# A change to a kernel

A Trainium2 kernel in raw Bass for eight cores. Each change is traced through the code before it is run; then its result is given, and at the end why.

## The inputs

From the reference program:

~~~python
kernel_name = 'mk_dlrm_tower_d1_rec_r8_030a97'
~~~

The reference program's inputs, by name, type and shape, before any split over the cores:

~~~text
dense_ctx: float32 [2048, 16]
ids: int32 [2048, 40]
tbl_0: float32 [12500, 32]
tbl_1: float32 [1250, 32]
tbl_2: float32 [12500, 32]
tbl_3: float32 [125000, 32]
tbl_4: float32 [1000, 32]
tbl_5: float32 [1250, 32]
tbl_6: float32 [12500, 32]
tbl_7: float32 [1250, 32]
tbl_8: float32 [125000, 32]
tbl_9: float32 [1000, 32]
tbl_10: float32 [1000, 32]
tbl_11: float32 [12500, 32]
tbl_12: float32 [1250, 32]
tbl_13: float32 [12500, 32]
tbl_14: float32 [1000, 32]
tbl_15: float32 [1250, 32]
tbl_16: float32 [1000, 32]
tbl_17: float32 [125000, 32]
tbl_18: float32 [12500, 32]
tbl_19: float32 [12500, 32]
tbl_20: float32 [12500, 32]
tbl_21: float32 [1250, 32]
tbl_22: float32 [12500, 32]
tbl_23: float32 [1000, 32]
tbl_24: float32 [1250, 32]
tbl_25: float32 [1250, 32]
tbl_26: float32 [1250, 32]
tbl_27: float32 [1000, 32]
tbl_28: float32 [12500, 32]
tbl_29: float32 [12500, 32]
tbl_30: float32 [12500, 32]
tbl_31: float32 [12500, 32]
tbl_32: float32 [1000, 32]
tbl_33: float32 [1000, 32]
tbl_34: float32 [12500, 32]
tbl_35: float32 [1000, 32]
tbl_36: float32 [12500, 32]
tbl_37: float32 [1250, 32]
tbl_38: float32 [1000, 32]
tbl_39: float32 [1000, 32]
W_top1: float32 [796, 512]
b_top1: float32 [512]
W_top2: float32 [512, 256]
b_top2: float32 [256]
W_top3: float32 [256, 1]
L0_rec_bilinear_matrices: float32 [780, 32, 32]
~~~

## The kernel

This version passes the check below. Parts that the changes do not touch are left out, as marked.

~~~python
from contextlib import ExitStack
import numpy as np
import concourse.bass as bass
from concourse import mybir
F32 = mybir.dt.float32
F32R = mybir.dt.float32r
I32 = mybir.dt.int32
ALU = mybir.AluOpType
ACT = mybir.ActivationFunctionType
AX = mybir.AxisListType
CORES = 8
NF = 40
E = 32
BATCH = 2048
B = BATCH // CORES
P = 128
TILES = B // P
NPAIR = NF * (NF - 1) // 2
DENSE = 16
H1, H2 = 512, 256
DIN = NPAIR + DENSE
BANK = 512
RUN = BANK // E
FAST = 256
M1, M2 = H1 // P, H2 // P
QUADS = P // E
DRING = 3
SRING = 3
TRING = 3
GMAX = 4
STACKS = 4
GROUPS = [(f, 4) for f in range(NF - 4, 0, -4)] + [(2, 2), (0, 2)]
NG = len(GROUPS)
CHUNKS = (16 * E,) * 5 + (64 * E, 51 * E)
NSEL = 5
UNIT = 2 * CHUNKS[0]
UNITS = NSEL * QUADS * CHUNKS[0] // UNIT
CUTS = 4
PIECES = [(c, n * x // cuts, n * (x + 1) // cuts)
          for c, n in enumerate(CHUNKS) for cuts in [1 if c < NSEL else CUTS] for x in range(cuts)]
NP = len(PIECES)
MLP = [("zt", 0)] + [("h1", m) for m in range(M1)] + [("h2", 0), ("y", 0)]
NMLP = len(MLP)
class Region:
    def __init__(self, b, j0=0, nj=0):
        self.b, self.j0, self.nj = b, j0, nj
        self.tail = b is None
        self.ii = [NF - 1] if self.tail else [2 * b, 2 * b + 1]
        self.n = NF // 2 if self.tail else 2 * nj
        self.kind = None
        self.z = self.w = None
        self.block = None
        self.off = None
    def runs(self):
        if self.tail:
            runs = [(NF - 1, a, min(RUN, self.n - a)) for a in range(0, self.n, RUN)]
        else:
            runs = [(i, x * self.nj, self.nj) for x, i in enumerate(self.ii)]
        return [(i, a * E, max(nj * E, FAST)) for i, a, nj in runs]
    def pairs(self):
        if self.tail:
            return [(NF - 1, j) for j in range(0, NF, 2)]
        return [(i, self.j0 + x + k) for x, i in enumerate(self.ii) for k in range(self.nj)]
class Plan:
    D_RUNS = (12, 15, 29, 31, 32)
    TAIL_AT = -11
    LATE_D = 2
    LOAD_AFTER = (-1, 0, -1, -1, 0, 1, -1, 0)
    TWO_SLOTS = 7
    POOL_BLK = (2, 3, 4)
    POOL_LEFT = (16, 16, 16)
    DVE_BLK = (0,)
    ACT_D = ((2,), (1, 2))
    ACT_PAIRS = 3
    URGENT = {"hi_w": -27.5, "lo_w": -11, "unit": 15, "save": 18, "hi": -7, "lo": 0, "tr": -34.5, "stack": -24,
              "mult": 28, "reduce": -36.5, "step": 0.5, "sum": 2, "bsum": -21, "mlp": 18.5, "mlp_save": -1,
              "pre": 13.5, "asum": -2}
    URGENT_LAST = {"hi_w": 32.5, "lo_w": -1, "unit": -5.5, "save": -22, "hi": -23.5, "lo": 2, "tr": -15,
                   "stack": -27.5, "mult": 8.5, "reduce": -4, "step": 2, "sum": 1, "bsum": -21, "mlp": 1,
                   "mlp_save": 6.5, "pre": -11.5, "asum": 3}
    NUDGE = {"step 62": -18, "sum 8 3": 15, "mlp 5 0": 12, "reduce 38": 12, "stack 1 6": 6, "hi 1 9": -6,
             "step 65": 6, "step 59": -3, "sum 7 14": -12, "sum 1 15": 6, "mult 53": -12, "lo_w 7": 6, "sum 3 16": -3}
    LOOK = 220
    ACT_FIXED, DVE_FIXED, SIGNAL, PASS = 60, 69, 350, 100
    GATHER_AT, GATHER = 7250, 1040
    LOAD_AT, LOAD = 4700, 730
    COPY_AT, COPY, COPY_AHEAD = 4510, 740, -11
    ACT_SUM = 214
    WARM = 34000
    def __init__(self):
        steps, run = [], 0
        blk, room = 0, P
        self.blk_n = [0]
# ... lines 94 to 119 left out
        r.kind = "D"
        steps.insert(len(steps) + self.TAIL_AT, r)
        self.steps = steps
        self.ns = ns = len(steps)
        self.end = TILES * ns
        self.nblk = len(self.blk_n)
        self.blk_z = [sum(self.blk_n[:k]) for k in range(self.nblk)]
        self.blk_first = [min(s for s, r in enumerate(steps) if r.block == k) for k in range(self.nblk)]
        self.blk_last = [max(s for s, r in enumerate(steps) if r.block == k) for k in range(self.nblk)]
        self.blk_steps = [[s for s, r in enumerate(steps) if r.block == k] for k in range(self.nblk)]
# ... lines 130 to 133 left out
        self.act_no = {g: x + 1 for x, g in enumerate(
            t * ns + self.d_steps[d] for t in range(TILES) for d in sorted(self.ACT_D[t]))}
        self.red_no = {g: x + 1 for x, g in enumerate(
            g for g in range(self.end) if (steps[g % ns].kind == "D" and g not in self.act_no) or
            (g >= (TILES - 1) * ns and steps[g % ns].block in self.DVE_BLK))}
        z = self.zd = sum(self.blk_n)
        late = self.d_steps[self.nd - self.LATE_D:]
        for s in self.d_steps:
# ... lines 142 to 160 left out
        self.rows = [None] * DIN
# ... lines 162 to 180 left out
            self.w_need.append([what for _, _, what in self.pieces[seen:need]])
            seen = max(seen, need)
        assert seen == len(self.pieces)
        of = {i: q for q, (f, n) in enumerate(GROUPS) for i in range(f, f + n)}
        self.x_need = [max(of[i] for i in r.ii) for r in steps]
        self.x_first = [min(s for s, r in enumerate(steps) if not r.tail and any(of[i] == q for i in r.ii))
                        for q in range(NG)]
        self.x_last = [max(s for s, r in enumerate(steps) if any(of[i] == q for i in r.ii)) for q in range(NG)]
        self.load_first = {}
        for q in range(NG):
            uses = [s for s, r in enumerate(steps) if any(of[j] == q for _, j in r.pairs())]
            self.load_first.setdefault(min(uses), []).append(q)
        self.rows_left = [E] * (TILES * self.nblk)
        for b, left in zip(self.POOL_BLK, self.POOL_LEFT):
            self.rows_left[self.nblk + b] = left
        for b in self.DVE_BLK:
            self.rows_left[(TILES - 1) * self.nblk + b] = 1
        counts = {"zt": self.kz, "h1": self.kc, "h2": M1 * M2, "y": M2}
        self.mlp_count = [counts[what] for what, _ in MLP]
        self.plan_orders()
    def plan_orders(self):
        steps, ns, nblk, end = self.steps, self.ns, self.nblk, self.end
        U = self.URGENT
        def gathered(t, q):
            f, n = GROUPS[q]
            return self.GATHER_AT + self.GATHER * (t * NF + NF - f)
# ... lines 207 to 212 left out
        done = {}
        copied = {}
        def when(what):
            kind = what[0]
            if kind == "gathered":
                return gathered(*what[1:])
            if kind == "loaded":
                return loaded[what[1]]
            if kind == "copied":
                c, q = what[1:]
                if c not in copied:
                    x = [when(("lo_w", x)) for x in range(NP) if PIECES[x][0] == c]
                    if c > NSEL:
                        x += [when(("copied", c - 1, QUADS - 1)), when(("unit", UNITS - 1))]
                    if None in x:
                        return None
                    copied[c] = max(x) + self.COPY_AT
                return copied[c] + self.COPY * CHUNKS[c] / CHUNKS[NSEL] * QUADS * (q + 1)
            if kind == "added":
                if what not in done:
                    g = what[1]
                    x = [when(("mult", g))]
                    y = [z for z in self.pool_steps if z < g]
                    if y:
                        x.append(when(("added", y[-1])))
                    if None in x:
                        return None
                    done[what] = max(x + [gathered(TILES - 1, NG - 1) - 1500]) + 150 + 2.1 * E // 2 * steps[g % ns].n
                return done[what]
            return done.get(what)
        self.pool_steps = [(TILES - 1) * ns + s for b in self.POOL_BLK for s in self.blk_steps[b]]
        def act(n):
            return n / 1.2 + self.ACT_FIXED
        def dve(n):
            return n / 0.96 + self.DVE_FIXED
# ... lines 248 to 251 left out
        kinds = {}
        def add(kind, what, engines, waits, urgency, t=0):
            lead = (self.URGENT_LAST if t else U)[kind] + self.NUDGE.get(" ".join(map(str, what)), 0)
            kinds.setdefault(kind, []).append((what, engines, waits, urgency + lead))
        for x, (c, lo, hi) in enumerate(PIECES):
            add("hi_w", ("hi_w", x), {"act": act(hi - lo) + 40}, [("loaded", x)], need_w[x])
# ... lines 258 to 261 left out
        for t in range(TILES):
            for q, (f, n) in enumerate(GROUPS):
                g, k = t * ns + self.x_first[q], t * NG + q
                old = [("tr",) + divmod(k - SRING, NG)] if k >= SRING else []
                add("hi", ("hi", t, q), {"act": act(n * E) + 40}, [("gathered", t, q)] + old, g, t)
                add("lo", ("lo", t, q), {"dve": dve(n * E)}, [("hi", t, q)], g, t)
                free = [("unit", UNITS - 1)] if f < 2 * QUADS and not t else []
                if t and q:
                    free.append(("step", self.x_last[q]))
                add("tr", ("tr", t, q), {"pe": n // 2 * self.PASS}, [("lo", t, q)] + free, g, t)
                add("stack", ("stack", t, q), {"act": 4 * act(n // 2 * P)}, [("tr", t, q)], g, t)
        def summed(g):
            if g not in self.act_no:
                return ("reduce", g)
            n = steps[g % ns].n
            return ("asum", g, (n - 1) // self.ACT_PAIRS * self.ACT_PAIRS)
        for g in range(end):
            t, s = divmod(g, ns)
            r = steps[s]
            waits = [("stack", t, self.x_need[s])]
            if t == 0:
                waits += [("save",) + w[1:] if w[0] == "unit" else ("copied",) + w[1:] for w in self.w_need[s]]
            add("step", ("step", g), {"pe": sum(c for _, _, c in r.runs()) / 2.4}, waits, g, t)
            waits = [("step", g)]
            if r.kind == "D":
                d = t * self.nd + self.d_index[s] - DRING
                if d >= 0:
                    waits.append(summed(d // self.nd * ns + self.d_steps[d % self.nd]))
                else:
                    waits += [("lo_w", x) for x in range(NSEL)]
            elif s == self.blk_first[r.block]:
                k = t * nblk + r.block
                if k == 1:
                    waits.append(("copied", NSEL, QUADS - 1))
                elif k > 1:
                    waits.append(("sum", k - 2, self.rows_left[k - 2] - 1))
            add("mult", ("mult", g), {"dve": dve(r.n * E)}, waits, g, t)
            if g in self.act_no:
                for x in range(0, r.n, self.ACT_PAIRS):
                    add("asum", ("asum", g, x), {"act": self.ACT_SUM * min(self.ACT_PAIRS, r.n - x)}, [("mult", g)], g, t)
            if g in self.red_no:
                add("reduce", ("reduce", g), {"dve": dve(r.n * E)}, [("mult", g)], g, t)
        for k in range(TILES * nblk - 1):
            t, b = divmod(k, nblk)
            rows = self.rows_left[k]
            by = (k + 2) // nblk * ns + self.blk_first[(k + 2) % nblk] if k + 2 < TILES * nblk else end
            for e in range(rows):
                last = t * ns + self.blk_last[b]
                by_whom = "reduce" if last in self.red_no else "added" if rows < E else "mult"
                waits = [(by_whom, last), ("bsum", k - 1)][:1 + (k > 0)] if e == 0 else []
                add("sum", ("sum", k, e), {"pe": self.PASS}, waits,
                    last + 2 + (by - last - 2) * (e + 1) / rows, t)
            add("bsum", ("bsum", k), {"act": act(P)}, [("sum", k, rows - 1)], by, t)
        for x, (what, m) in enumerate(MLP):
            g = ns + U["mlp"] * (x + 1) / len(MLP)
            for c in range(self.mlp_count[x]):
                waits = []
                if c == 0:
                    waits = [("mlp_save", x - 1)] if x else []
                    if what == "zt":
                        waits += [summed(s) for s in self.d_steps]
                    if what == "h1":
                        waits += [("bsum", nblk - 1)]
                add("mlp", ("mlp", x, c), {"pe": self.PASS * (1 if what == "zt" else 2)}, waits, g - U["mlp"])
            add("mlp_save", ("mlp_save", x), {"act": act(P) * (M2 if what in ("zt", "h2") else 1)},
                [("mlp", x, self.mlp_count[x] - 1)], g)
        for c in range(nblk - 1):
            add("pre", ("pre", c), {"pe": 2 * M1 * self.PASS}, [("bsum", (TILES - 1) * nblk + c)], end + c)
        free = {"act": 4700, "dve": 1000, "pe": 5000}
        self.order = {e: [] for e in free}
        self.slot, self.before = {}, {}
# ... lines 333 to 337 left out
        def slot_of(what):
            best = None
            for x in slots:
                t = 0 if used[x] is None else when(("save" if used[x][0] == "unit" else "mult", used[x][1]))
                if t is not None and (best is None or t < best[0]):
                    best = (t, x)
            return best
# ... lines 345 to 403 left out
def build_tower(nc, args, out, plan):
    steps, ns, nd, nblk = plan.steps, plan.ns, plan.nd, plan.nblk
    kc, kz = plan.kc, plan.kz
    ndmax = max(r.n for r in steps if r.kind == "D")
    tables = [args[f"tbl_{f}"] for f in range(NF)]
    ids, dense = args["ids"], args["dense_ctx"]
    out_rows = out.rearrange("(t b) o -> t (o b)", b=P)
    last = TILES - 1
    with ExitStack() as ctx:
        def sb(name, shape, dt=F32):
            return ctx.enter_context(nc.sbuf_tensor(name, shape, dt))
        def psum(name, shape, dt=F32):
            return ctx.enter_context(nc.psum_tensor(name, shape, dt))
        def sem(name):
            return ctx.enter_context(nc.semaphore(name))
        w_stack = sb("w_stack", [P, NPAIR * E], F32R)
        x_stack = sb("x_stack", [P, (NF + GMAX) * P], F32R)
        prod_blk = [sb(f"prod_blk{k}", [P, E * P]) for k in range(2)]
        prod_d = sb("prod_d", [P, DRING, ndmax * E])
        emb = [sb(f"emb{t}", [P, NF * E]) for t in range(TILES)]
        split = sb("split", [P, SRING, GMAX, 2, E])
        idx = [sb(f"idx{t}", [P, NF], I32) for t in range(TILES)]
        z = [sb(f"z{t}", [P, plan.nz]) for t in range(TILES)]
        zt = [sb(f"zt{t}", [P, kc, P]) for t in range(TILES)]
# ... lines 428 to 435 left out
        ident = sb("ident", [P, P])
        t_ps = psum("t_ps", [P, TRING, 2 * BANK])
        side_ps = psum("side_ps", [P, BANK])
        sum_ps = psum("sum_ps", [P, BANK])[:, 0:P]
# ... lines 440 to 443 left out
        piece_split = [sem(f"piece_split{x}") for x in range(NP)]
# ... lines 445 to 450 left out
        idx_in = [sem(f"idx_in{t}") for t in range(TILES)]
        dense_in = sem("dense_in")
        gathered = [[[sem(f"gathered{t}_{q}_{h}") for h in range(2)] for q in range(NG)] for t in range(TILES)]
        hi_done = sem("hi_done")
        lo_done = sem("lo_done")
        stack_tr = sem("stack_tr")
        stack_ready = sem("stack_ready")
        t_ready = sem("t_ready")
        prod_done = sem("prod_done")
        dsum_done = sem("dsum_done")
# ... lines 461 to 470 left out
        h2_end_act = sem("h2_end_act")
        h2_end_dve = sem("h2_end_dve")
        act_summed = sem("act_summed")
        pool_added = sem("pool_added")
        pool_summed = sem("pool_summed")
        y_end_done = sem("y_end_done")
        y_end_saved = sem("y_end_saved")
        y_stored = sem("y_stored")
# ... lines 479 to 491 left out
            raw.append(a[:, 0:n])
            lo_part.append(a[:, 0:n].bitcast(F32R))
            hi_part.append(a[:, n:2 * n].bitcast(F32R))
        sel = x_stack[:, 0:2 * QUADS * P].rearrange("p (q h m) -> p q h m", h=2, m=P)
        def rows_of(t, q):
            f, n = GROUPS[q]
            return emb[t][:, f * E:(f + n) * E].rearrange("p (f e) -> p f e", e=E)
        def split_of(t, q):
            return split[:, (t * NG + q) % SRING, 0:GROUPS[q][1], :, :]
        def pairs_of(r, t, slot):
            if r.tail:
                xj = emb[t][:, :].rearrange("p (b two e) -> p b two e", two=2, e=E)[:, :, 0, :]
                return t_ps[:, slot, 0:r.n * E].rearrange("p (n e) -> p n e", e=E), xj
            w = emb[t][:, r.j0 * E:(r.j0 + r.nj) * E]
            xj = bass.AP(w.tensor, w.offset, [list(w.ap[0]), [E, 2], [E, r.nj], [1, E]])
            tv = t_ps[:, slot, :].rearrange("p (two n e) -> p two n e", two=2, e=E)
            return tv[:, :, 0:r.nj, :], xj
        def blk_view(k):
            return prod_blk[k % 2][:, :].rearrange("p (e n) -> p e n", n=P)
        def blk_z(k):
            b = k - last * nblk
            return emb[0][:, b * P:b * P + plan.blk_n[b]]
        def x_col(i, t):
            return (i + (GMAX if i >= NF - GMAX and t == 1 else 0)) * P
        h1_end = [t_ps[:, plan.free_slot, x * BANK:x * BANK + M1 // 2 * P] for x in range(2)]
        busy = [x for x in range(TRING) if x != plan.free_slot]
        h2_end = [t_ps[:, busy[0], x * BANK:x * BANK + P] for x in range(M2)]
        y_end = t_ps[0:1, busy[1], 0:P]
        block = ctx.enter_context(nc.Block())
        @block.sync
        def _(sp):
            def load_piece(x):
                c, a, b = PIECES[x]
                sp.dma_start(raw[c][:, a:b], args[f"w_chunk{c}"][:, a:b]).then_inc(piece_in[x], 16)
            def copy_chunk(c):
                for x, (of, _, _) in enumerate(PIECES):
                    if of == c:
                        sp.wait_ge(piece_split[x], 1)
                n = CHUNKS[c]
                for q in range(QUADS):
                    col = plan.chunk_at[c] + q * n
                    for quad in range(QUADS):
                        part = hi_part[c] if quad < QUADS // 2 else lo_part[c]
                        sp.dma_start(w_stack[quad * E:(quad + 1) * E, col:col + n].bitcast(F32),
                                     part[q * E:(q + 1) * E, :].bitcast(F32)).then_inc(copied[c][q], 16)
            sp.dma_start(idx[0][:, :], ids[0:P, :]).then_inc(idx_in[0], 16)
            for x in range(NSEL):
                load_piece(x)
            sp.dma_start(idx[1][:, :], ids[P:2 * P, :]).then_inc(idx_in[1], 16)
            for x in range(NSEL, NP):
                q = plan.LOAD_AFTER[x - NSEL]
                if q >= 0:
                    for h in range(2):
                        sp.wait_ge(gathered[0][q][h], 16 * GROUPS[q][1] // 2)
                load_piece(x)
            copy_chunk(NSEL)
            sp.wait_ge(unit_made, UNITS)
            copy_chunk(NSEL + 1)
            zc = plan.z_dense - plan.zd
            for t in range(TILES):
                sp.dma_start(z[t][:, zc:zc + DENSE], dense[t * P:(t + 1) * P, :]).then_inc(dense_in, 16)
            for q in range(QUADS):
                sp.wait_ge(copied[NSEL + 1][q], 16 * QUADS)
            for c, (a, m) in enumerate(plan.kchunks):
                sp.dma_start(w1[0:m, c, :], args["w1"][a:a + m, :]).then_inc(w1_in, 16)
            sp.dma_start(w2[:, :, :], args["W_top2"].rearrange("(k p) n -> p k n", p=P)).then_inc(consts_in, 16)
            sp.dma_start(w3[:, :], args["w3"]).then_inc(consts_in, 16)
            sp.dma_start(b1[:, :], args["b1"]).then_inc(consts_in, 16)
            sp.dma_start(b2[:, :], args["b2"]).then_inc(consts_in, 16)
        @block.gpsimd
        def _(pool):
            for t in range(TILES):
                pool.wait_ge(idx_in[t], 16)
                if t == last:
                    for c in range(NSEL):
                        pool.wait_ge(piece_split[c], 1)
                for q, (f0, n) in enumerate(GROUPS):
                    for x, f in enumerate(range(f0 + n - 1, f0 - 1, -1)):
                        if x >= 2:
                            pool.wait_ge(gathered[t][q][x % 2], 16 * (x // 2))
                        elif t or q:
                            before_t, before_q = (t, q - 1) if q else (t - 1, NG - 1)
                            pool.wait_ge(gathered[before_t][before_q][x], 16 * GROUPS[before_q][1] // 2)
                        pool.indirect_dma_start(
                            out=emb[t][:, f * E:(f + 1) * E], out_offset=None, in_=tables[f],
                            in_offset=bass.IndirectOffsetOnAxis(ap=idx[t][:, f:f + 1], axis=0),
                        ).then_inc(gathered[t][q][x % 2], 16)
            adds = 0
            for b, left in zip(plan.POOL_BLK, plan.POOL_LEFT):
                blk = blk_view(last * nblk + b)
                for x in range(0, len(plan.blk_steps[b]), 2):
                    some = plan.blk_steps[b][x:x + 2]
                    h, mine = E // 2, {}
                    while h >= left:
                        for s in some:
                            a, n = steps[s].off, steps[s].n
                            if h == E // 2:
                                pool.wait_ge(prod_done, last * ns + s + 1)
                            else:
                                pool.wait_ge(pool_added, mine[s])
                            m = pool.tensor_tensor(blk[:, 0:h, a:a + n], blk[:, 0:h, a:a + n],
                                                   blk[:, h:2 * h, a:a + n], ALU.add)
                            if h == left:
                                m.then_inc(pool_summed, 1)
                            else:
                                m.then_inc(pool_added, 1)
                                adds += 1
                                mine[s] = adds
                        h //= 2
        @block.scalar
        def _(act):
            act.dma_start(ident[:, :], args["ident"]).then_inc(ident_in, 16)
            act.wait_ge(ident_in, 16)
            act.wait_ge(sel_zero, 1)
# ... lines 606 to 675 left out
            def save_z(c):
                rows = plan.kchunks[c][1]
                act.wait_ge(z_end_tr, c - nblk + 1)
                act.copy(zt[last][0:rows, c, :],
                         side_ps[0:rows, (c - nblk) * P:(c - nblk + 1) * P]).then_inc(z_end_saved, 1)
# ... lines 681 to 691 left out
            act.wait_ge(y_end_done, 1)
            act.copy(y_row[last][:, :], y_end).then_inc(y_end_saved, 1)
            act.wait_ge(y_end_saved, 1)
            act.dma_start(out_rows[last:last + 1, :], y_row[last][:, :]).then_inc(y_stored, 16)
            act.wait_ge(y_stored, 16 * TILES)
        @block.vector
        def _(dve):
            dve.memset(sel.bitcast(F32), 0.0).then_inc(sel_zero, 1)
            def reduce(g):
                t, b = divmod(g, ns)
                r = steps[b]
                dve.wait_ge(prod_done, g + 1)
                if r.kind == "P":
                    k = t * nblk + r.block
                    part = prod_blk[k % 2][:, r.off * E:(r.off + r.n) * E].rearrange("p (n e) -> p n e", e=E)
                    dve.tensor_reduce(blk_z(k)[:, r.off:r.off + r.n], part, AX.X, ALU.add).then_inc(dsum_done, 1)
                    return
                k = plan.d_index[b]
                dve.tensor_reduce(z[t][:, r.z - plan.zd:r.z - plan.zd + r.n],
                                  prod_d[:, (t * nd + k) % DRING, 0:r.n * E].rearrange("p (n e) -> p n e", e=E),
                                  AX.X, ALU.add).then_inc(dsum_done, 1)
            for what, *n in plan.order["dve"]:
                if what == "lo_w":
# ... lines 715 to 717 left out
                    dve.tensor_tensor(lo_part[c][:, a:b], raw[c][:, a:b], hi_part[c][:, a:b].bitcast(F32),
                                      ALU.subtract).then_inc(piece_split[x], 1)
                elif what == "save":
                    u, = n
                    dve.wait_ge(unit_made, u + 1)
                    dve.tensor_copy(w_stack[:, u * UNIT:(u + 1) * UNIT],
                                    t_ps[:, plan.slot["unit", u], 0:UNIT]).then_inc(unit_saved[u], 1)
                elif what == "lo":
                    t, q = n
                    for h in range(2):
                        dve.wait_ge(gathered[t][q][h], 16 * GROUPS[q][1] // 2)
                    dve.wait_ge(hi_done, t * NG + q + 1)
                    part = split_of(t, q)
                    dve.tensor_tensor(part[:, :, 1, :], rows_of(t, q), part[:, :, 0, :],
# ... lines 732 to 734 left out
                else:
                    g, = n
                    t, s = divmod(g, ns)
                    r = steps[s]
                    for q in plan.load_first.get(s, []):
                        for h in range(2):
                            dve.wait_ge(gathered[t][q][h], 16 * GROUPS[q][1] // 2)
                    dve.wait_ge(t_ready, g + 1)
                    tv, xj = pairs_of(r, t, plan.slot["step", g])
                    if r.kind == "P":
                        k = t * nblk + r.block
                        if s == plan.blk_first[r.block]:
                            if k == 1:
                                for q in range(QUADS):
                                    dve.wait_ge(copied[NSEL][q], 16 * QUADS)
                            elif k > 1:
                                dve.wait_ge(bsum_done, k - 1)
                        if g in plan.red_no:
                            dst = prod_blk[k % 2][:, r.off * E:(r.off + r.n) * E].rearrange(
                                "p (two n e) -> p two n e", two=2, e=E)
                        else:
                            dst = blk_view(k)[:, :, r.off:r.off + r.n].rearrange("p e (two n) -> p two n e", two=2)
                    else:
                        k = t * nd + plan.d_index[s]
                        if k == 0:
                            for c in range(NSEL):
                                dve.wait_ge(piece_split[c], 1)
                        if k >= DRING:
                            before, d = divmod(k - DRING, nd)
                            before = before * ns + plan.d_steps[d]
                            if before in plan.act_no:
                                dve.wait_ge(act_summed, plan.act_no[before])
                            else:
                                dve.wait_ge(dsum_done, plan.red_no[before])
                        dst = prod_d[:, k % DRING, 0:r.n * E]
                        if r.tail:
                            dst = dst.rearrange("p (n e) -> p n e", e=E)
                        else:
                            dst = dst.rearrange("p (two n e) -> p two n e", two=2, e=E)
                    dve.tensor_tensor(dst, tv, xj, ALU.mult).then_inc(prod_done, 1)
            dve.wait_ge(h1_end_done, 2)
            for m in range(M1 // 2, M1):
                dve.tensor_scalar(h1t[:, m, :], h1_end[1][:, (m - M1 // 2) * P:(m - M1 // 2 + 1) * P],
                                  b1[:, m:m + 1], 0.0, ALU.add, ALU.max).then_inc(h1_end_dve, 1)
            dve.wait_ge(h2_end_done, 2)
            dve.tensor_scalar(h2t[:, 1, :], h2_end[1], b2[:, 1:2], 0.0, ALU.add, ALU.max).then_inc(h2_end_dve, 1)
        @block.tensor
        def _(pe):
            pe.wait_ge(ident_in, 16)
            def sum_block(k, lo, hi):
                n = plan.blk_n[k % nblk]
                left = plan.rows_left[k]
                done = k // nblk * ns + plan.blk_last[k % nblk]
                if lo == 0:
                    if done in plan.red_no:
                        pe.wait_ge(dsum_done, plan.red_no[done])
                    elif left < E:
                        pe.wait_ge(pool_summed, sum(len(plan.blk_steps[x]) for x in plan.POOL_BLK if x <= k - nblk))
                    pe.wait_ge(prod_done, done + 1)
                    if k:
                        pe.wait_ge(bsum_saved, k)
                for e in range(lo, hi):
                    part = blk_z(k) if done in plan.red_no else blk_view(k)[:, e, 0:n]
                    m = pe.matmul(sum_ps[0:n, :], part, ident[:, :],
                                  start=(e == 0), stop=(e == left - 1), is_transpose=True)
                if hi == left:
                    m.then_inc(bsum_done, 1)
            def layer1_end(x, c):
                n = plan.kchunks[c][1]
                first, stop = x * M1 // 2, (x + 1) * M1 // 2
                for m in range(first, stop):
                    i = pe.matmul(h1_end[x][:, (m - first) * P:(m - first + 1) * P], w1[0:n, c, m * P:(m + 1) * P],
                                  zt[last][0:n, c, :], start=(c == 0 and m == first),
                                  stop=(c == kc - 1 and m == stop - 1))
                return i
            def wait_slot(what):
                if plan.before[what]:
                    kind, n = plan.before[what]
                    if kind == "unit":
                        pe.wait_ge(unit_saved[n], 1)
                    else:
                        pe.wait_ge(prod_done, n + 1)
            pe.wait_ge(sel_ready, 2)
            groups = stages = 0
            for what, *n in plan.order["pe"]:
# ... lines 820 to 898 left out
                else:
                    c, = n
                    pe.wait_ge(prod_done, plan.free_after + 1)
                    pe.wait_ge(bsum_saved, last * nblk + c + 1)
                    for x in range(2):
                        layer1_end(x, c)
            def turn_z(c):
                a, n = plan.kchunks[c]
                pe.matmul(side_ps[0:n, (c - nblk) * P:(c - nblk + 1) * P], z[last][:, a - plan.zd:a - plan.zd + n],
                          ident[:, :], start=True, stop=True, is_transpose=True).then_inc(z_end_tr, 1)
            pe.wait_ge(mlp_saved, NMLP)
            pe.wait_ge(stack_ready, STACKS * TILES * NG)
            pe.wait_ge(dsum_done, sum(y < last * ns + plan.d_steps[nd - plan.LATE_D] for y in plan.red_no))
            if plan.act_no:
                pe.wait_ge(act_summed, len(plan.act_no))
            turn_z(nblk)
            sum_block(TILES * nblk - 1, 0, plan.rows_left[TILES * nblk - 1])
            pe.wait_ge(z_end_saved, 1)
            for x in range(2):
                layer1_end(x, nblk)
            pe.wait_ge(dsum_done, plan.red_no[last * ns + plan.d_steps[nd - 1]])
            turn_z(nblk + 1)
            pe.wait_ge(bsum_saved, TILES * nblk)
            for x in range(2):
                layer1_end(x, nblk - 1)
            pe.wait_ge(z_end_saved, 2)
            for x in range(2):
                layer1_end(x, nblk + 1).then_inc(h1_end_done, 1)
            pe.wait_ge(prod_done, TILES * ns)
            for k in range(M1):
                if k < M1 // 2:
# ... lines 930 to 941 left out
def kernel(**inputs):
    from concourse import bacc
    from concourse.bass_utils import run_bass_kernel_spmd
    plan = Plan()
    def number(i, j):
        i, j = min(i, j), max(i, j)
        return i * (2 * NF - i - 1) // 2 + (j - i - 1)
    w_bil = np.asarray(inputs["L0_rec_bilinear_matrices"])[[number(*p) for p in plan.w_pairs]]
    swapped = np.array([i > j for i, j in plan.w_pairs])
    w_bil[swapped] = w_bil[swapped].transpose(0, 2, 1)
    w_bil = w_bil.transpose(1, 0, 2).reshape(E, NPAIR * E)
    w1_rows = [NPAIR + k - plan.z_dense if r is None else number(*r) for k, r in enumerate(plan.rows)]
    host = {
        "dense_ctx": np.asarray(inputs["dense_ctx"]),
        "ids": np.asarray(inputs["ids"]),
# ... lines 957 to 971 left out
    for name, a in host.items():
# ... lines 973 to 975 left out
        args[name] = nc.dram_tensor(f"in_{name}", shape, mybir.dt.from_np(a.dtype), kind="ExternalInput").ap()
    out = nc.dram_tensor("out_y", (B, 1), F32, kind="ExternalOutput").ap()
# ... lines 978 to 980 left out
        mine = dict(shared)
# ... lines 982 to 987 left out
~~~

## The check

Each version is built for the chip and then run in the instruction-level simulator with its race detector on. The run must end, and the outputs must be finite and agree with the reference within bounds. A version can fail by a data race, a semaphore race, a deadlock, NaN or inf, wrong values, a read of memory that it has not written, or a refusal by the build. The simulator fills memory that was never written with NaN and refuses most reads of bytes that still belong to an earlier tile.

## Change 1, to the kernel above

~~~diff
--- before.py
+++ after.py
@@ -28,6 +28,8 @@
 SRING = 3
 TRING = 3
 GMAX = 4
+AHEAD = 2
+XRING = 5
 STACKS = 4
 GROUPS = [(f, 4) for f in range(NF - 4, 0, -4)] + [(2, 2), (0, 2)]
 NG = len(GROUPS)
@@ -67,9 +69,6 @@
     LATE_D = 2
     LOAD_AFTER = (-1, 0, -1, -1, 0, 1, -1, 0)
     TWO_SLOTS = 7
-    POOL_BLK = (2, 3, 4)
-    POOL_LEFT = (16, 16, 16)
-    DVE_BLK = (0,)
     ACT_D = ((2,), (1, 2))
     ACT_PAIRS = 3
     URGENT = {"hi_w": -27.5, "lo_w": -11, "unit": 15, "save": 18, "hi": -7, "lo": 0, "tr": -34.5, "stack": -24,
@@ -78,11 +77,10 @@
     URGENT_LAST = {"hi_w": 32.5, "lo_w": -1, "unit": -5.5, "save": -22, "hi": -23.5, "lo": 2, "tr": -15,
                    "stack": -27.5, "mult": 8.5, "reduce": -4, "step": 2, "sum": 1, "bsum": -21, "mlp": 1,
                    "mlp_save": 6.5, "pre": -11.5, "asum": 3}
-    NUDGE = {"step 62": -18, "sum 8 3": 15, "mlp 5 0": 12, "reduce 38": 12, "stack 1 6": 6, "hi 1 9": -6,
-             "step 65": 6, "step 59": -3, "sum 7 14": -12, "sum 1 15": 6, "mult 53": -12, "lo_w 7": 6, "sum 3 16": -3}
+    NUDGE = {}
     LOOK = 220
     ACT_FIXED, DVE_FIXED, SIGNAL, PASS = 60, 69, 350, 100
-    GATHER_AT, GATHER = 7250, 1040
+    GATHER_AT, GATHER = 6500, 1600
     LOAD_AT, LOAD = 4700, 730
     COPY_AT, COPY, COPY_AHEAD = 4510, 740, -11
     ACT_SUM = 214
@@ -134,8 +132,7 @@
         self.act_no = {g: x + 1 for x, g in enumerate(
             t * ns + self.d_steps[d] for t in range(TILES) for d in sorted(self.ACT_D[t]))}
         self.red_no = {g: x + 1 for x, g in enumerate(
-            g for g in range(self.end) if (steps[g % ns].kind == "D" and g not in self.act_no) or
-            (g >= (TILES - 1) * ns and steps[g % ns].block in self.DVE_BLK))}
+            g for g in range(self.end) if steps[g % ns].kind == "D" and g not in self.act_no)}
         z = self.zd = sum(self.blk_n)
         late = self.d_steps[self.nd - self.LATE_D:]
         for s in self.d_steps:
@@ -181,7 +178,7 @@
             self.w_need.append([what for _, _, what in self.pieces[seen:need]])
             seen = max(seen, need)
         assert seen == len(self.pieces)
-        of = {i: q for q, (f, n) in enumerate(GROUPS) for i in range(f, f + n)}
+        self.group_of = of = {i: q for q, (f, n) in enumerate(GROUPS) for i in range(f, f + n)}
         self.x_need = [max(of[i] for i in r.ii) for r in steps]
         self.x_first = [min(s for s, r in enumerate(steps) if not r.tail and any(of[i] == q for i in r.ii))
                         for q in range(NG)]
@@ -190,14 +187,11 @@
         for q in range(NG):
             uses = [s for s, r in enumerate(steps) if any(of[j] == q for _, j in r.pairs())]
             self.load_first.setdefault(min(uses), []).append(q)
-        self.rows_left = [E] * (TILES * self.nblk)
-        for b, left in zip(self.POOL_BLK, self.POOL_LEFT):
-            self.rows_left[self.nblk + b] = left
-        for b in self.DVE_BLK:
-            self.rows_left[(TILES - 1) * self.nblk + b] = 1
         counts = {"zt": self.kz, "h1": self.kc, "h2": M1 * M2, "y": M2}
         self.mlp_count = [counts[what] for what, _ in MLP]
         self.plan_orders()
+    def x_slot(self, t, q):
+        return TILES + (t * (NG - 1) + q - 1) % XRING if q else t
     def plan_orders(self):
         steps, ns, nblk, end = self.steps, self.ns, self.nblk, self.end
         U = self.URGENT
@@ -216,6 +210,8 @@
             kind = what[0]
             if kind == "gathered":
                 return gathered(*what[1:])
+            if kind == "spread":
+                return gathered(*what[1:]) + 2000
             if kind == "loaded":
                 return loaded[what[1]]
             if kind == "copied":
@@ -228,19 +224,8 @@
                         return None
                     copied[c] = max(x) + self.COPY_AT
                 return copied[c] + self.COPY * CHUNKS[c] / CHUNKS[NSEL] * QUADS * (q + 1)
-            if kind == "added":
-                if what not in done:
-                    g = what[1]
-                    x = [when(("mult", g))]
-                    y = [z for z in self.pool_steps if z < g]
-                    if y:
-                        x.append(when(("added", y[-1])))
-                    if None in x:
-                        return None
-                    done[what] = max(x + [gathered(TILES - 1, NG - 1) - 1500]) + 150 + 2.1 * E // 2 * steps[g % ns].n
-                return done[what]
             return done.get(what)
-        self.pool_steps = [(TILES - 1) * ns + s for b in self.POOL_BLK for s in self.blk_steps[b]]
+        of = self.group_of
         def act(n):
             return n / 1.2 + self.ACT_FIXED
         def dve(n):
@@ -265,9 +250,14 @@
                 old = [("tr",) + divmod(k - SRING, NG)] if k >= SRING else []
                 add("hi", ("hi", t, q), {"act": act(n * E) + 40}, [("gathered", t, q)] + old, g, t)
                 add("lo", ("lo", t, q), {"dve": dve(n * E)}, [("hi", t, q)], g, t)
-                free = [("unit", UNITS - 1)] if f < 2 * QUADS and not t else []
-                if t and q:
-                    free.append(("step", self.x_last[q]))
+                free = []
+                if q:
+                    ring = t * (NG - 1) + q - 1
+                    if ring >= XRING:
+                        old_t, old_q = divmod(ring - XRING, NG - 1)
+                        free.append(("step", old_t * ns + self.x_last[old_q + 1]))
+                    elif ring >= XRING - 2:
+                        free.append(("unit", UNITS - 1))
                 add("tr", ("tr", t, q), {"pe": n // 2 * self.PASS}, [("lo", t, q)] + free, g, t)
                 add("stack", ("stack", t, q), {"act": 4 * act(n // 2 * P)}, [("tr", t, q)], g, t)
         def summed(g):
@@ -282,7 +272,7 @@
             if t == 0:
                 waits += [("save",) + w[1:] if w[0] == "unit" else ("copied",) + w[1:] for w in self.w_need[s]]
             add("step", ("step", g), {"pe": sum(c for _, _, c in r.runs()) / 2.4}, waits, g, t)
-            waits = [("step", g)]
+            waits = [("step", g), ("spread", t, of[min(j for _, j in r.pairs())])]
             if r.kind == "D":
                 d = t * self.nd + self.d_index[s] - DRING
                 if d >= 0:
@@ -294,7 +284,7 @@
                 if k == 1:
                     waits.append(("copied", NSEL, QUADS - 1))
                 elif k > 1:
-                    waits.append(("sum", k - 2, self.rows_left[k - 2] - 1))
+                    waits.append(("sum", k - 2, E - 1))
             add("mult", ("mult", g), {"dve": dve(r.n * E)}, waits, g, t)
             if g in self.act_no:
                 for x in range(0, r.n, self.ACT_PAIRS):
@@ -303,12 +293,11 @@
                 add("reduce", ("reduce", g), {"dve": dve(r.n * E)}, [("mult", g)], g, t)
         for k in range(TILES * nblk - 1):
             t, b = divmod(k, nblk)
-            rows = self.rows_left[k]
+            rows = E
             by = (k + 2) // nblk * ns + self.blk_first[(k + 2) % nblk] if k + 2 < TILES * nblk else end
             for e in range(rows):
                 last = t * ns + self.blk_last[b]
-                by_whom = "reduce" if last in self.red_no else "added" if rows < E else "mult"
-                waits = [(by_whom, last), ("bsum", k - 1)][:1 + (k > 0)] if e == 0 else []
+                waits = [("mult", last), ("bsum", k - 1)][:1 + (k > 0)] if e == 0 else []
                 add("sum", ("sum", k, e), {"pe": self.PASS}, waits,
                     last + 2 + (by - last - 2) * (e + 1) / rows, t)
             add("bsum", ("bsum", k), {"act": act(P)}, [("sum", k, rows - 1)], by, t)
@@ -417,10 +406,11 @@
         def sem(name):
             return ctx.enter_context(nc.semaphore(name))
         w_stack = sb("w_stack", [P, NPAIR * E], F32R)
-        x_stack = sb("x_stack", [P, (NF + GMAX) * P], F32R)
+        x_stack = sb("x_stack", [P, (TILES + XRING) * GMAX * P], F32R)
         prod_blk = [sb(f"prod_blk{k}", [P, E * P]) for k in range(2)]
         prod_d = sb("prod_d", [P, DRING, ndmax * E])
         emb = [sb(f"emb{t}", [P, NF * E]) for t in range(TILES)]
+        emb_e = [sb(f"emb_e{t}", [P, E * NF]) for t in range(TILES)]
         split = sb("split", [P, SRING, GMAX, 2, E])
         idx = [sb(f"idx{t}", [P, NF], I32) for t in range(TILES)]
         z = [sb(f"z{t}", [P, plan.nz]) for t in range(TILES)]
@@ -451,6 +441,7 @@
         idx_in = [sem(f"idx_in{t}") for t in range(TILES)]
         dense_in = sem("dense_in")
         gathered = [[[sem(f"gathered{t}_{q}_{h}") for h in range(2)] for q in range(NG)] for t in range(TILES)]
+        spread = sem("spread")
         hi_done = sem("hi_done")
         lo_done = sem("lo_done")
         stack_tr = sem("stack_tr")
@@ -471,8 +462,6 @@
         h2_end_act = sem("h2_end_act")
         h2_end_dve = sem("h2_end_dve")
         act_summed = sem("act_summed")
-        pool_added = sem("pool_added")
-        pool_summed = sem("pool_summed")
         y_end_done = sem("y_end_done")
         y_end_saved = sem("y_end_saved")
         y_stored = sem("y_stored")
@@ -492,7 +481,7 @@
             raw.append(a[:, 0:n])
             lo_part.append(a[:, 0:n].bitcast(F32R))
             hi_part.append(a[:, n:2 * n].bitcast(F32R))
-        sel = x_stack[:, 0:2 * QUADS * P].rearrange("p (q h m) -> p q h m", h=2, m=P)
+        sel = x_stack[:, (TILES + XRING) * GMAX * P - 2 * QUADS * P:].rearrange("p (q h m) -> p q h m", h=2, m=P)
         def rows_of(t, q):
             f, n = GROUPS[q]
             return emb[t][:, f * E:(f + n) * E].rearrange("p (f e) -> p f e", e=E)
@@ -502,17 +491,20 @@
             if r.tail:
                 xj = emb[t][:, :].rearrange("p (b two e) -> p b two e", two=2, e=E)[:, :, 0, :]
                 return t_ps[:, slot, 0:r.n * E].rearrange("p (n e) -> p n e", e=E), xj
+            if r.kind == "P":
+                w = emb_e[t][:, r.j0:r.j0 + r.nj]
+                xj = bass.AP(w.tensor, w.offset, [list(w.ap[0]), [1, 2], [NF, E], [1, r.nj]])
+                tv = t_ps[:, slot, :].rearrange("p (two c) -> p two c", two=2)[:, :, 0:r.nj * E]
+                return tv.rearrange("p two (e n) -> p two e n", e=E), xj
             w = emb[t][:, r.j0 * E:(r.j0 + r.nj) * E]
             xj = bass.AP(w.tensor, w.offset, [list(w.ap[0]), [E, 2], [E, r.nj], [1, E]])
             tv = t_ps[:, slot, :].rearrange("p (two n e) -> p two n e", two=2, e=E)
             return tv[:, :, 0:r.nj, :], xj
         def blk_view(k):
             return prod_blk[k % 2][:, :].rearrange("p (e n) -> p e n", n=P)
-        def blk_z(k):
-            b = k - last * nblk
-            return emb[0][:, b * P:b * P + plan.blk_n[b]]
         def x_col(i, t):
-            return (i + (GMAX if i >= NF - GMAX and t == 1 else 0)) * P
+            q = plan.group_of[i]
+            return (plan.x_slot(t, q) * GMAX + i - GROUPS[q][0]) * P
         h1_end = [t_ps[:, plan.free_slot, x * BANK:x * BANK + M1 // 2 * P] for x in range(2)]
         busy = [x for x in range(TRING) if x != plan.free_slot]
         h2_end = [t_ps[:, busy[0], x * BANK:x * BANK + P] for x in range(M2)]
@@ -560,44 +552,35 @@
             sp.dma_start(b2[:, :], args["b2"]).then_inc(consts_in, 16)
         @block.gpsimd
         def _(pool):
-            for t in range(TILES):
-                pool.wait_ge(idx_in[t], 16)
-                if t == last:
-                    for c in range(NSEL):
-                        pool.wait_ge(piece_split[c], 1)
-                for q, (f0, n) in enumerate(GROUPS):
-                    for x, f in enumerate(range(f0 + n - 1, f0 - 1, -1)):
-                        if x >= 2:
-                            pool.wait_ge(gathered[t][q][x % 2], 16 * (x // 2))
-                        elif t or q:
-                            before_t, before_q = (t, q - 1) if q else (t - 1, NG - 1)
-                            pool.wait_ge(gathered[before_t][before_q][x], 16 * GROUPS[before_q][1] // 2)
-                        pool.indirect_dma_start(
-                            out=emb[t][:, f * E:(f + 1) * E], out_offset=None, in_=tables[f],
-                            in_offset=bass.IndirectOffsetOnAxis(ap=idx[t][:, f:f + 1], axis=0),
-                        ).then_inc(gathered[t][q][x % 2], 16)
-            adds = 0
-            for b, left in zip(plan.POOL_BLK, plan.POOL_LEFT):
-                blk = blk_view(last * nblk + b)
-                for x in range(0, len(plan.blk_steps[b]), 2):
-                    some = plan.blk_steps[b][x:x + 2]
-                    h, mine = E // 2, {}
-                    while h >= left:
-                        for s in some:
-                            a, n = steps[s].off, steps[s].n
-                            if h == E // 2:
-                                pool.wait_ge(prod_done, last * ns + s + 1)
-                            else:
-                                pool.wait_ge(pool_added, mine[s])
-                            m = pool.tensor_tensor(blk[:, 0:h, a:a + n], blk[:, 0:h, a:a + n],
-                                                   blk[:, h:2 * h, a:a + n], ALU.add)
-                            if h == left:
-                                m.then_inc(pool_summed, 1)
-                            else:
-                                m.then_inc(pool_added, 1)
-                                adds += 1
-                                mine[s] = adds
-                        h //= 2
+            def landed(t, f):
+                q = plan.group_of[f]
+                x = GROUPS[q][0] + GROUPS[q][1] - 1 - f
+                pool.wait_ge(gathered[t][q][x % 2], 16 * (x // 2 + 1))
+            def turn_rows(t, f):
+                pool.tensor_copy(emb_e[t][:, :].rearrange("p (e f) -> p e f", f=NF)[:, :, f],
+                                 emb[t][:, f * E:(f + 1) * E]).then_inc(spread, 1)
+            def gather(t, f):
+                q = plan.group_of[f]
+                x = GROUPS[q][0] + GROUPS[q][1] - 1 - f
+                pool.indirect_dma_start(
+                    out=emb[t][:, f * E:(f + 1) * E], out_offset=None, in_=tables[f],
+                    in_offset=bass.IndirectOffsetOnAxis(ap=idx[t][:, f:f + 1], axis=0),
+                ).then_inc(gathered[t][q][x % 2], 16)
+            fields = [(t, f) for t in range(TILES) for f in range(NF - 1, -1, -1)]
+            for k, (t, f) in enumerate(fields):
+                if f == NF - 1:
+                    pool.wait_ge(idx_in[t], 16)
+                    if t == last:
+                        for c in range(NSEL):
+                            pool.wait_ge(piece_split[c], 1)
+                if k >= AHEAD:
+                    landed(*fields[k - AHEAD])
+                gather(t, f)
+                if k >= AHEAD:
+                    turn_rows(*fields[k - AHEAD])
+            for k in range(len(fields) - AHEAD, len(fields)):
+                landed(*fields[k])
+                turn_rows(*fields[k])
         @block.scalar
         def _(act):
             act.dma_start(ident[:, :], args["ident"]).then_inc(ident_in, 16)
@@ -701,11 +684,6 @@
                 t, b = divmod(g, ns)
                 r = steps[b]
                 dve.wait_ge(prod_done, g + 1)
-                if r.kind == "P":
-                    k = t * nblk + r.block
-                    part = prod_blk[k % 2][:, r.off * E:(r.off + r.n) * E].rearrange("p (n e) -> p n e", e=E)
-                    dve.tensor_reduce(blk_z(k)[:, r.off:r.off + r.n], part, AX.X, ALU.add).then_inc(dsum_done, 1)
-                    return
                 k = plan.d_index[b]
                 dve.tensor_reduce(z[t][:, r.z - plan.zd:r.z - plan.zd + r.n],
                                   prod_d[:, (t * nd + k) % DRING, 0:r.n * E].rearrange("p (n e) -> p n e", e=E),
@@ -737,8 +715,7 @@
                     t, s = divmod(g, ns)
                     r = steps[s]
                     for q in plan.load_first.get(s, []):
-                        for h in range(2):
-                            dve.wait_ge(gathered[t][q][h], 16 * GROUPS[q][1] // 2)
+                        dve.wait_ge(spread, t * NF + NF - GROUPS[q][0])
                     dve.wait_ge(t_ready, g + 1)
                     tv, xj = pairs_of(r, t, plan.slot["step", g])
                     if r.kind == "P":
@@ -749,11 +726,7 @@
                                     dve.wait_ge(copied[NSEL][q], 16 * QUADS)
                             elif k > 1:
                                 dve.wait_ge(bsum_done, k - 1)
-                        if g in plan.red_no:
-                            dst = prod_blk[k % 2][:, r.off * E:(r.off + r.n) * E].rearrange(
-                                "p (two n e) -> p two n e", two=2, e=E)
-                        else:
-                            dst = blk_view(k)[:, :, r.off:r.off + r.n].rearrange("p e (two n) -> p two n e", two=2)
+                        dst = blk_view(k)[:, :, r.off:r.off + r.n].rearrange("p e (two n) -> p two e n", two=2)
                     else:
                         k = t * nd + plan.d_index[s]
                         if k == 0:
@@ -783,21 +756,14 @@
             pe.wait_ge(ident_in, 16)
             def sum_block(k, lo, hi):
                 n = plan.blk_n[k % nblk]
-                left = plan.rows_left[k]
-                done = k // nblk * ns + plan.blk_last[k % nblk]
                 if lo == 0:
-                    if done in plan.red_no:
-                        pe.wait_ge(dsum_done, plan.red_no[done])
-                    elif left < E:
-                        pe.wait_ge(pool_summed, sum(len(plan.blk_steps[x]) for x in plan.POOL_BLK if x <= k - nblk))
-                    pe.wait_ge(prod_done, done + 1)
+                    pe.wait_ge(prod_done, k // nblk * ns + plan.blk_last[k % nblk] + 1)
                     if k:
                         pe.wait_ge(bsum_saved, k)
                 for e in range(lo, hi):
-                    part = blk_z(k) if done in plan.red_no else blk_view(k)[:, e, 0:n]
-                    m = pe.matmul(sum_ps[0:n, :], part, ident[:, :],
-                                  start=(e == 0), stop=(e == left - 1), is_transpose=True)
-                if hi == left:
+                    m = pe.matmul(sum_ps[0:n, :], blk_view(k)[:, e, 0:n], ident[:, :],
+                                  start=(e == 0), stop=(e == E - 1), is_transpose=True)
+                if hi == E:
                     m.then_inc(bsum_done, 1)
             def layer1_end(x, c):
                 n = plan.kchunks[c][1]
@@ -912,7 +878,7 @@
             if plan.act_no:
                 pe.wait_ge(act_summed, len(plan.act_no))
             turn_z(nblk)
-            sum_block(TILES * nblk - 1, 0, plan.rows_left[TILES * nblk - 1])
+            sum_block(TILES * nblk - 1, 0, E)
             pe.wait_ge(z_end_saved, 1)
             for x in range(2):
                 layer1_end(x, nblk)
@@ -950,6 +916,12 @@
     swapped = np.array([i > j for i, j in plan.w_pairs])
     w_bil[swapped] = w_bil[swapped].transpose(0, 2, 1)
     w_bil = w_bil.transpose(1, 0, 2).reshape(E, NPAIR * E)
+    for r in plan.steps:
+        if r.kind == "P":
+            for x in range(2):
+                a = (r.w + x * r.nj) * E
+                run = w_bil[:, a:a + r.nj * E].reshape(E, r.nj, E)
+                w_bil[:, a:a + r.nj * E] = run.transpose(0, 2, 1).reshape(E, r.nj * E)
     w1_rows = [NPAIR + k - plan.z_dense if r is None else number(*r) for k, r in enumerate(plan.rows)]
     host = {
         "dense_ctx": np.asarray(inputs["dense_ctx"]),
~~~

### Trace

1. Hunks in diff order.
- Constants: AHEAD and XRING added; the POOL_BLK, POOL_LEFT and DVE_BLK knobs removed; NUDGE emptied; gather timing estimates changed.
- `red_no` keeps only D steps; `group_of` and `x_slot` added; `rows_left` removed.
- Planner: a "spread" time, "added" removed, `tr` waits rewritten for a ring, `mult` waits on spread, sums always E rows.
- Buffers: `x_stack` goes from 44 to 28 columns of P; `emb_e` added; semaphore `spread` added, `pool_added` and `pool_summed` removed.
- `sel` moves to the end of `x_stack`; `pairs_of` gets an (e, n) form for P; `blk_z` removed; `x_col` goes through `x_slot`.
- Pool body: gathers plus `turn_rows`; the block adds are removed.
- DVE: P reduction removed, wait on `spread`, one `dst` form for P.
- PE: `sum_block` always runs E transposes.
- Host: P runs of `w_bil` are permuted.

2. Gather semaphores. Could two DMAs in flight share one count? `gathered[t][q][x % 2]` is shared by x and x+2 of a group of four. Before `gather` of field k, the code runs `landed(*fields[k - AHEAD])` with AHEAD = 2. In group (36,4), f=39, 38, 37, 36 give x=0..3. Before x=2 the wait is 16 on half 0; before x=3 it is 16 on half 1. Later, before the next group's first two fields, the waits are 32. Groups of two use each half once. The Trainium skill's DMA page warns that a shared semaphore is unsafe with two DMAs in flight; here the first always reaches 16 before the second is issued.

3. Who writes `emb_e` before its first read? `turn_rows` copies `emb[t]` columns f*E..f*E+31 to column f of the (e f) view, after `landed` for that same field. There are 80 turns: two trail the gathers, and the closing loop does the last two. After field f of tile t, the count is t*40 + 40 - f. DVE waits `t * NF + NF - GROUPS[q][0]`: 4 for q=0, 20 for the group at 20, 40 for f0=0, then 44 to 80 on tile 1. Each matches. `spread` has one incrementing engine, and the turns write separate columns, so the Q7 cross-core warning does not apply: no turn reads another turn's output. D and tail steps read `emb` itself, ordered by DMA, Pool wait, turn, `spread`, DVE wait.

4. Can the delayed turns make a cycle? Tile 0's fields 1 and 0 are turned only after Pool waits `piece_split[c]` for c below 5 at the start of tile 1. DVE supplies those from `lo_w`. Field 0 is used by the tail pair (39,0), field 1 by b=0 and thus late. The first D product waits `piece_split` too, and `lo_w` feeds the units that supply early weights. No `lo_w` depends on `spread`. The planner does not model this delay in "spread", but that time is only an estimate.

5. The `x_stack` ring. NG is 11: nine fours and two twos. Group 0 keeps slot t, 0 or 1. Others use 2 + (10t + q - 1) % 5. Tile 0 q=1..5 take 2..6, q=6 takes 2 again; tile 1 q=1 has ring 10, slot 2, predecessor ring 5, which is tile 0 q=6. The planner's divmod(5,10) gives (0,5), then `old_q + 1` = 6. For ring 19, 14 gives (1,4), q=5. Both agree. The wait puts `tr` after the predecessor's last step on PE; matmuls complete in program order as the Trainium skill's TensorE page states, and Act's stack copies follow the transpose through `stack_tr`.

6. `sel`. It spans columns (28-8)*128 = 2560 to 3583, exactly slots 5 and 6, ring indices 3 and 4. `elif ring >= XRING - 2` makes those wait for the last unit; later users follow through ring predecessors. Group 0 is kept for the tail's i=39, so nothing overwrites it. Both i of a pair 2b, 2b+1 lie in one aligned group, and the runs walk the regions by pairs of fields; the exact step ordering is partly left out. The stack copy's destination is left out too; group columns remain contiguous under `x_col`.

7. Values. Host permutation takes run a = (r.w + x*r.nj)*E from (n, e) to (e, n). `runs` places x=1 at offset nj*E, the same base. PSUM is read as two halves of 512, first nj*E columns, as (e, n). `xj` has steps [1,2], [NF,E], [1,nj] from j0, so it reads emb_e[e, j0+x+n], matching `pairs`. The maximum j is j0+nj, at most 39. `dst` is (two, e, n) of `blk_view`, starting at r.off. All three have three free dims of equal size. Extra columns from FAST padding land outside the slice. D runs stay unpermuted on both sides. The permutation precedes `host`, so chunk data cut from it carries the order.

8. Removed blocks. `pool_summed` and its PE wait go together, as do the P reduction and the `dsum_done` wait in `sum_block`. `red_no` renumbers from D only, and all printed users index it with D steps. `sum_block` waits `prod_done` through the block's last step; `stop` at e=31 matches the increment at hi == E. The block buffer reuse still waits `bsum_done, k - 1`. The final call passes E. Users in omitted lines cannot be checked.

9. Legality. Pool touches only SBUF; its copy is 32 elements with output step 160 bytes, slow but allowed. DVE still has one PSUM input plus one SBUF input. `emb_e` is not seen as a staging home; the staging list is unchanged.

10. Space. `x_stack` goes from 22528 to 14336 bytes, and `emb_e` adds 2*5120 = 10240, so the growth is 2048 bytes per partition. Visible large tensors: w_stack 99840, x_stack 14336, prod_blk 32768, emb 10240, emb_e 10240, split 3072, idx 320, ident 512, total 171328. prod_d is at most 12288, giving 183616. The `z`, `zt`, `w1`, `w2` and MLP buffers could add near 30 KiB if none alias, against about 212992 usable. The declarations of `w1`, `w2` and the MLP buffers are left out, so the total cannot be formed. This stays open as a narrow risk.

11. Weighing. The riskiest new access is the DVE read of `emb_e`, closed by `dve.wait_ge(spread, t * NF + NF - GROUPS[q][0])`; next is the ring overwrite of `x_stack`, closed by the `tr` after `step` order on PE. Host permutation, PSUM view and operand order agree. The remaining doubts are space and an ordering failure in omitted planner lines. The forecast is a pass.

Verdict before the run: it passes the check (chance of passing: 77 in 100).

### Result

The version passed the check.

## Why change 1 passed

A near version failed with a semaphore race:

~~~text
SemaphoreRace: Pool (I-146) waits for semaphore $166 gathered0_0_0 >= 16, which can be met by Pool (I-138) (incremented it to 16) and also by Pool (I-144) (incremented it to 32): on hardware the wait may pass after either.
~~~

From that version to this one:

~~~diff
--- before.py
+++ after.py
@@ -553,8 +553,9 @@
         @block.gpsimd
         def _(pool):
-            def turn_rows(t, f):
+            def landed(t, f):
                 q = plan.group_of[f]
                 x = GROUPS[q][0] + GROUPS[q][1] - 1 - f
                 pool.wait_ge(gathered[t][q][x % 2], 16 * (x // 2 + 1))
+            def turn_rows(t, f):
                 pool.tensor_copy(emb_e[t][:, :].rearrange("p (e f) -> p e f", f=NF)[:, :, f],
                                  emb[t][:, f * E:(f + 1) * E]).then_inc(spread, 1)
@@ -573,8 +574,11 @@
                         for c in range(NSEL):
                             pool.wait_ge(piece_split[c], 1)
+                if k >= AHEAD:
+                    landed(*fields[k - AHEAD])
                 gather(t, f)
                 if k >= AHEAD:
                     turn_rows(*fields[k - AHEAD])
             for k in range(len(fields) - AHEAD, len(fields)):
+                landed(*fields[k])
                 turn_rows(*fields[k])
         @block.scalar
~~~

The easiest place to break was the Pool gather loop. Fields x and x+2 of a four-field group share `gathered[t][q][x % 2]`, and the rewrite removed the old guard `pool.wait_ge(gathered[t][q][x % 2], 16 * (x // 2))` that preceded each gather with x >= 2.

The line that keeps it right is `landed(*fields[k - AHEAD])`, placed before `gather(t, f)`. With AHEAD = 2, the gather of x=2 is issued only after half 0 has reached 16, so 16 can only mean x=0. The gather of x=3 does the same on half 1. The next group's first two gathers wait for 32.

The near version had that wait inside `turn_rows`, which runs after `gather`. There, x=2 of tile 0, group 0 was already issued when Pool waited for 16. The message shows this: I-146 waits for `gathered0_0_0 >= 16`, which I-138 (to 16) and I-144 (to 32) can both meet; these are the gathers of x=0 and x=2, the only instructions that increment that semaphore.

The deciding rule comes from the message. The Trainium skill's DMA page gives the chip side: with two DMAs in flight on one semaphore, increments from the later one can fill the count before the earlier data has landed, so `turn_rows` could copy stale rows. That is not run on a chip.

The trace in hindsight. The forecast was right. Step 2 decided it: it took the shared half semaphore, the waits of 16 before x=2 and x=3 and of 32 before the next group, and closed it with `landed` ahead of `gather`.



Step 4's "No `lo_w` depends on `spread`" holds for direct waits only. DVE's issue order, in which a `lo_w` could follow a product that waits on `spread`, is not printed, so that part rested on a guess. The staging remark in step 9, the unseen users in step 8 and the total in step 10 rested on left-out declarations.

The pass settles those doubts for the build and the simulator: the kernel fitted, the run ended and the values agreed. It settles nothing about the chip.

To carry over. When a gather loop is restructured and several DMAs share a semaphore, check that the later DMA that increments the same semaphore is ordered after the wait for the earlier DMA's count, or after the increments which that wait counts, not merely that the wait comes before the data is used.
